# A change to a kernel

A Trainium2 kernel in raw Bass. Each change is traced through the code before it is run; then its result is given, and at the end why.

## The inputs

From the reference program:

~~~python
kernel_name = 'mk_gps_d1_gnn_r8_7035f7'
~~~

The reference program's inputs, by name, type and shape:

~~~text
x: float32 [6250, 256]
src: int32 [100000]
dst: int32 [100000]
edge_type_8: int32 [100000]
L0_gnn_bases: float32 [2, 30, 256, 256]
L0_gnn_coeffs: float32 [2, 8, 30]
L0_gnn_self_loops: float32 [2, 256, 256]
L0_mix_wq: float32 [256, 256]
L0_mix_bq: float32 [256]
L0_mix_wk: float32 [256, 256]
L0_mix_bk: float32 [256]
L0_mix_wv: float32 [256, 256]
L0_mix_bv: float32 [256]
L0_mix_wo: float32 [256, 256]
L0_mix_bo: float32 [256]
L0_ffn_router_w: float32 [32, 256]
L0_ffn_router_b: float32 [32]
L0_ffn_W1: float32 [32, 256, 64]
L0_ffn_b1: float32 [32, 64]
L0_ffn_W2: float32 [32, 64, 256]
L0_ffn_b2: float32 [32, 256]
~~~

## The kernel

This version passes the check below. Parts that the changes do not touch are left out, as marked.

~~~python
from contextlib import ExitStack
import numpy as np
import concourse.bass as bass
from concourse import mybir
F32 = mybir.dt.float32
F32R = mybir.dt.float32r
BF16 = mybir.dt.bfloat16
I32 = mybir.dt.int32
ALU = mybir.AluOpType
ACT = mybir.ActivationFunctionType
AX = mybir.AxisListType
ds = bass.ds
P = 128
N, D = 6250, 256
NB = -(-N // P)
NP = NB * P
LAST = N - (NB - 1) * P
H2 = D // P
NE = 100000
# ... lines 20 to 26 stand in the diff
RG = 16
FREE = 2
HALF = 2
ROW = D + 4
SKIP = 1 << 20
XS, XG = 16, 4
WARM = 116
HD = 32
E, HID = 32, 64
# ... lines 36 to 39 left out
def take(eng, sem, n=1):
    eng.wait_ge(sem, n)
    eng.sem_inc(sem, -n)
class Scope:
    def __init__(self, nc, ctx, tag):
        self.nc, self.ctx, self.tag = nc, ctx, tag
    def sb(self, name, shape, dt=F32):
        return self.ctx.enter_context(self.nc.sbuf_tensor(f"{self.tag}_{name}", shape, dt))
    def ps(self, name, shape, dt=F32):
        return self.ctx.enter_context(self.nc.psum_tensor(f"{self.tag}_{name}", shape, dt))
    def sem(self, name):
        return self.nc.alloc_semaphore(f"{self.tag}_{name}")
def blocks_in_twos(eng, step):
    step(0, 0, False)
    with eng.Fori(0, NB // 2) as i:
        step(i * 2 + 1, 1, True)
        step(i * 2 + 2, 0, True)
class Shared:
    def __init__(self, nc, ctx):
        s = Scope(nc, ctx, "g")
        self.xT = s.sb("xT", [P, H2, NP])
        self.dst = s.sb("dst", [P, NTP])
        self.idx = s.sb("idx", [P, NTP], I32)
# ... lines 63 to 68 left out
        self.dinv = s.sb("dinv", [P, NB])
        self.kvn = s.sb("kvn", [P, H2, P + P // HD])
        self.dve_own, self.scattered = s.sem("dve_own"), s.sem("scattered")
# ... lines 72 to 93 stand in the diff
    PIECE = 2048
# ... lines 95 to 102 stand in the diff
        s = Scope(nc, ctx, "pre")
        xs = s.sb("xs", [P, NB, D])
        st = s.sb("st", [P, G, 6])
# ... lines 106 to 115 stand in the diff
        bf = s.sb("bf", [P, 1])
        bi = s.sb("bi", [P, 1], I32)
        iti = s.sb("iti", [P, P], I32)
        bni = s.sb("bni", [P, NB + 1], I32)
        uio = s.sb("uio", [1, NG - RG], I32)
        ush = s.sb("ush", [1, NG - RG], I32)
        idi = s.sb("idi", [P, P], I32)
# ... lines 123 to 164 stand in the diff
                    eng.wait_ge(w_ps, 4 * (n - BUF + 1))
# ... lines 166 to 177 stand in the diff
        def _(eng):
            eng.memset(cf[:, :, :], 0.0).then_inc(cf_zero, 1)
            eng.memset(xs[:, NB - 1, :], 0.0).then_inc(x_pad, 1)
            eng.iota(idi[:, :], [[-1, P]], base=0, channel_multiplier=1).then_inc(io, 1)
            eng.iota(iti[:, :], [[1, P]], base=0, channel_multiplier=0).then_inc(io, 1)
# ... lines 183 to 188 stand in the diff
            eng.dma_start(dl[:, :], a["dst"][P - 1:P, :].to_broadcast([P, NTP])).then_inc(e_in, 16)
            eng.wait_ge(bi_ok, 1)
# ... lines 191 to 195 left out
        def _(eng):
            V = nc.vector
# ... lines 198 to 213 stand in the diff
                    ins = V.tensor_scalar(xs[:, c * G + j, :], xs[:, c * G + j, :], mv[:, c % 2, j, 0:1],
                                          sd[:, c % 2, 1, j:j + 1], ALU.subtract, ALU.mult)
                ins.then_inc(xn_ok, 1)
            def low_part(b):
                eng.wait_ge(high_ok, b + 1)
                if b >= 2:
                    eng.wait_ge(chunk_ok, NC * (b - 1))
                V.tensor_tensor(low[:, b % 2, :, :], g.xT[:, :, b * P:(b + 1) * P], high[:, b % 2, :, :],
                                ALU.subtract).then_inc(low_ok, 1)
# ... lines 223 to 229 stand in the diff
                seq(V.tensor_reduce(bf[:, :], before[:, :], AX.X, ALU.add))
                V.tensor_copy(bi[:, :], bf[:, :]).then_inc(bi_ok, 1)
                seq(V.tensor_scalar(ush[:, :], dl[0:1, TPG - 1:(NG - RG) * TPG:TPG], 7, None, ALU.logical_shift_right))
# ... lines 233 to 235 left out
            V.tensor_scalar(g.ident[:, :], idi[:, :], 0.0, None, ALU.is_equal).then_inc(const_ok, 1)
            V.memset(g.zero[:, :], 0.0)
# ... lines 238 to 252 stand in the diff
            def turn(b):
                if b % G == 0:
                    eng.wait_ge(xn_ok, b // G + 1)
                if b >= 4 and b % 2 == 0:
                    eng.wait_ge(xT_ok, b // 2 - 1)
                for h in range(H2):
                    mm = nc.tensor.transpose(pT[:, b % 4, h * P:(h + 1) * P], xs[:, b, h * P:(h + 1) * P],
                                             g.ident[:, :])
                if b % 2 or b == NB - 1:
                    mm.then_inc(xT_ps, 1)
            def weights(n):
                eng.wait_ge(bs_in[n % BUF], 64 * (n // BUF + 1))
                for q in range(4):
                    i = 4 * n + q
                    if i >= 2:
                        eng.wait_ge(w_sb, i - 1)
                    nc.tensor.matmul(psum[0:4 * R, 6 + i % 2, :], cf[:, n // NPC, :], bs[:, n % BUF, q * 512:(q + 1) * 512],
                                     start=True, stop=True).then_inc(w_ps, 1)
            def multiply(b):
# ... lines 272 to 278 stand in the diff
                            mm = nc.tensor.matmul(psum[:, n, 0:hi - lo], x[i][:, h, :], w[j][:, h, lo:hi],
# ... lines 280 to 296 stand in the diff
                eng.wait_ge(var_ok, c + 1)
                nc.scalar.activation(sd[:, c % 2, 0, :], mv[:, c % 2, :, 1], ACT.Sqrt, bias=eps[:, :]).then_inc(std_ok, 1)
            def turned(b):
                n = min(2, NB - b)
                eng.wait_ge(xT_ps, b // 2 + 1)
                nc.scalar.copy(g.xT[:, :, b * P:(b + n) * P].rearrange("p h (k n) -> p k h n", k=n),
                               pT[:, b % 4:b % 4 + n, :].rearrange("p k (h n) -> p k h n", h=H2)).then_inc(xT_ok, 1)
            def weights(n):
                if n >= 2:
                    eng.wait_ge(w_out[n % 2], 16 * (n // 2))
                for q in range(4):
                    i = 4 * n + q
                    eng.wait_ge(w_ps, i + 1)
                    nc.scalar.copy(wst[:, n % 2, q * 512:(q + 1) * 512], psum[0:4 * R, 6 + i % 2, :]).then_inc(w_sb, 1)
                eng.wait_ge(w_sb, 4 * n + 4)
# ... lines 312 to 317 stand in the diff
                    eng.wait_ge(stored[b % 2], 16 * (b // 2))
                for n, (lo, hi) in enumerate(CH):
                    eng.wait_ge(chunk_ok, NC * b + n + 1)
# ... lines 321 to 346 stand in the diff
class Aggregate:
    def __init__(self, nc, s, g, l):
# ... lines 349 to 353 left out
        self.pagg = s.ps("pagg", [P, 2, 512])
        sems = g.agg_sems
        self.pairs = s.sem("pairs")
        self.groups_in, self.gate, self.ring_ok = sems["groups_in"], sems["gate"], sems["ring_ok"]
        self.landed = [s.sem(f"landed{j}") for j in range(RG)]
        self.agg_ok, self.agg_free = sems["agg_ok"], sems["agg_free"]
# ... lines 360 to 364 left out
    def count(self, eng, between=None):
        for q in range(NG):
            eng.wait_ge(self.landed[q % RG], 16 * sum(min(TPG, NT - p * TPG) for p in range(q % RG, q + 1, RG)))
            eng.sem_inc(self.groups_in, 1)
            if between:
                between(q)
    def gather(self, eng):
        for q in range(NG):
            if q >= RG and q % FREE == 0:
                last = eng.value_load(self.g.reuse[0:1, q + FREE - 1 - RG:q + FREE - RG], min_val=2, max_val=NG + NB)
                eng.wait_ge(self.pairs, last)
                eng.sem_inc(self.gate, 1)
            for t in range(min(TPG, NT - q * TPG)):
                at = q * TPG + t
# ... lines 379 to 381 left out
    def begin(self, eng):
        eng.sem_inc(self.agg_free, 2)
        for h in range(HALF):
            eng.sem_inc(self.oh_free[h], 1)
# ... lines 386 to 403 left out
    def sum(self, eng, b, k):
        nc, g, pagg, n = self.nc, self.g, self.pagg, TPG // HALF
# ... lines 406 to 408 left out
        with eng.Fori(q0, q1 + 1) as q:
            eng.wait_ge(self.groups_in, q + 1)
            for h in range(HALF):
                take(eng, self.oh_ok[h])
                for i in range(n):
                    t = h * n + i
                    mm = nc.tensor.matmul(pagg[:, k, 0:self.width], self.oh[:, h, i, :],
                                          self.ring[:, ds(q & (RG - 1), 1), t, 0:self.width].rearrange("p o n -> p (o n)"),
                                          start=False, stop=False, skip_group_check=True)
                    if t == 0:
                        mm.then_inc(self.pairs, 1)
                    elif i == n - 1:
                        mm.then_inc(self.oh_free[h], 1)
# ... lines 422 to 438 stand in the diff
        bkv = s.sb("bkv", [P, 2 * D])
        cut = s.sb("cut", [P, 2, H2, P])
# ... lines 441 to 445 left out
        mask = s.sb("mask", [P, P])
# ... lines 447 to 452 stand in the diff
        wr_in, kv_in, zrow_ok, zeroed = (s.sem(n) for n in ("wr_in", "kv_in", "zrow_ok", "zeroed"))
        xn_ok, xT_ps, high_ok, low_ok, split_ok = (s.sem(n) for n in ("xn_ok", "xT_ps", "high_ok", "low_ok", "split_ok"))
# ... lines 455 to 461 stand in the diff
        mat = lambda name: a[name].rearrange("(h p) d -> p h d", p=P)
        block = ctx.enter_context(nc.Block())
        @block.sync
        def _(eng):
            ZT = MAXT // XS
            def zeros(q):
                if q % 12 == 6 and q // 12 < XS:
# ... lines 469 to 475 stand in the diff
            eng.dma_start(bkv[:, D:2 * D], row("L0_mix_bv")).then_inc(kv_in, 16)
# ... lines 477 to 483 stand in the diff
            agg.gather(eng)
        @block.vector
        def _(eng):
            V = nc.vector
# ... lines 488 to 496 stand in the diff
                V.scalar_tensor_tensor(out=kf[:, k, :], in0=ke[:, k, :], scalar=1.0, in1=kr[:, k, :],
                                       op0=ALU.min, op1=ALU.add).then_inc(kf_ok, 1)
            def finish(b, k):
# ... lines 500 to 508 stand in the diff
                take(eng, p_ok)
                V.tensor_tensor(kt[:, k, :], pk[:, 0:D], bkv[:, 0:D], ALU.add).then_inc(kt_ok, 1)
                V.tensor_tensor(vb[:, k, :, 0:P], pk[:, D:2 * D].rearrange("p (h n) -> p h n", h=H2),
                                bkv[:, D:2 * D].rearrange("p (h n) -> p h n", h=H2), ALU.add).then_inc(p_free, 1)
# ... lines 513 to 519 stand in the diff
            eng.sem_inc(p_free, 1)
            agg.begin(eng)
            V.memset(zrow[:, :], 0.0).then_inc(zrow_ok, 1)
            eng.wait_ge(zrow_ok, 1)
            V.memset(zrow[:, D:D + 1].bitcast(I32), SKIP).then_inc(zrow_ok, 1)
# ... lines 525 to 529 left out
            for h in range(H2):
# ... lines 531 to 539 stand in the diff
            for h in range(H2):
                V.tensor_tensor(g.kvn[:, h, 0:P], pkv[:, h * D:h * D + P], mask[:, :], ALU.mult)
                ins = V.tensor_copy(ksum[:, h:h + 1], pkv[:, h * D + P:h * D + P + 1])
            seq(ins)
            for h in range(H2):
                ins = V.tensor_scalar(g.kvn[:, h, P:], mask[:, 0:P:HD], ksum[:, h:h + 1], None, ALU.mult)
# ... lines 546 to 553 stand in the diff
                mm.then_inc(p_ok, 1)
            def outer(k, last=False):
                take(eng, kf_ok)
                n = LAST if last else P
                for h in range(H2):
                    mm = nc.tensor.matmul(pkv[:, h * D:h * D + P + 2], kf[0:n, k, h * P:(h + 1) * P], vb[0:n, k, h, :],
                                          start=False, stop=(last and h == H2 - 1), skip_group_check=True)
                if last:
                    mm.then_inc(kv_done, 1)
            def multiply():
                take(eng, low_ok)
                x, w = (high, low), (whigh, wlow)
                for n in range(2 * W):
                    take(eng, chunk_free)
                    for h in range(H2):
                        for i, j in ((0, 0), (0, 1), (1, 0)):
                            mm = nc.tensor.matmul(pm[:, n % W, 0:CW], x[i][:, h, :], w[j][:, h, n * CW:(n + 1) * CW],
# ... lines 571 to 576 stand in the diff
                    outer(1 - k)
                    multiply()
                take(eng, xn_ok)
                for h in range(H2):
# ... lines 581 to 587 stand in the diff
            outer((NB - 1) % 2, last=True)
            multiply()
# ... lines 590 to 598 stand in the diff
                    take(eng, chunk_ok)
                    ins = nc.scalar.copy(rows[:, k, n * CW:(n + 1) * CW], pm[:, n % W, 0:CW])
                    ins.then_inc(chunk_free if n < 2 * W - 1 else rows_ok, 1)
# ... lines 602 to 613 stand in the diff
                nc.scalar.activation(ke[:, k, :], kt[:, k, :], ACT.Exp)
                nc.scalar.activation(kr[:, k, :], kt[:, k, :], ACT.Relu).then_inc(er_ok, 1)
# ... lines 616 to 637 stand in the diff
        rw = s.sb("rw", [P, H2, E])
# ... lines 639 to 642 left out
        wo = s.sb("wo", [P, H2, D])
        bo = s.sb("bo", [P, D])
        bq = s.sb("bq", [P, H2])
        cut = s.sb("cut", [P, H2, P])
# ... lines 647 to 649 left out
        pT = s.ps("pT", [P, 2 * H2, P])
        pq = s.ps("pq", [P, 512])
        pnd = s.ps("pnd", [P, 2, 512])
# ... lines 653 to 659 stand in the diff
        mat = lambda name: a[name].rearrange("(h p) d -> p h d", p=P)
        block = ctx.enter_context(nc.Block())
        def steps(eng, step):
# ... lines 663 to 667 left out
            for n in range(4 + (NB - 10) // 2 * 2, END + 1):
                step(n, n % 2, lambda lag, n=n: 0 <= n + lag < NB)
        @block.sync
        def _(eng):
# ... lines 672 to 677 stand in the diff
        @block.gpsimd
# ... lines 679 to 682 left out
        def _(eng):
# ... lines 684 to 689 left out
            def step(n, k, there):
# ... lines 691 to 695 left out
                if feature:
                    take(eng, grown)
                    ins = V.scalar_tensor_tensor(out=qf[:, k, :, :], in0=qe[:, j, :, :], scalar=1.0, in1=qr[:, j, :, :],
                                                 op0=ALU.min, op1=ALU.add)
                if attended:
                    both = pnd[:, j, 0:H2 * (P + C)].rearrange("p (h w) -> p h w", h=H2)
# ... lines 702 to 723 stand in the diff
                                          .to_broadcast([P, H2, C, HD]), ALU.mult)
# ... lines 725 to 732 left out
            V.memset(r.x2[:, :, D + 3:ROW], 0.0)
# ... lines 734 to 740 stand in the diff
        def _(eng):
            def step(n, k, there):
                j = 1 - k
                if there(0):
                    agg.sum(eng, n, k)
                if there(3) or there(1) or there(-2):
# ... lines 747 to 754 stand in the diff
                            mm = nc.tensor.transpose(pT[:, at + h, :], src[:, j, h * P:(h + 1) * P], g.ident[:, :])
                if there(0) and not there(3):
                    mm.then_inc(projected, 1)
                if there(-3):
                    for h in range(H2):
                        mm = nc.tensor.matmul(pq[:, D:D + E], turned[:, H2 + h, :], rw[:, h, :], start=(h == 0), stop=(h == H2 - 1))
                if there(5):
                    for o in range(H2):
                        for h in range(H2):
                            mm = nc.tensor.matmul(pq[:, o * P:(o + 1) * P], wq[:, h, o * P:(o + 1) * P], cut[:, h, :],
                                                  start=(h == 0), stop=(h == H2 - 1))
                mm.then_inc(queried, 1)
                if there(3):
                    for h in range(H2):
                        mm = nc.tensor.matmul(pnd[:, k, h * (P + C):(h + 1) * (P + C)], qf[:, j, h, :], g.kvn[:, h, :],
# ... lines 770 to 776 stand in the diff
        def _(eng):
            def cut_of(n):
                return nc.scalar.copy(cut[:, :, :], g.xT[:, :, ds(n * P, P)])
            def step(n, k, there):
                take(eng, queried)
                if there(5):
                    for h in range(H2):
                        nc.scalar.activation(qe[:, k, h, :], pq[:, h * P:(h + 1) * P], ACT.Exp, bias=bq[:, h:h + 1])
                        ins = nc.scalar.activation(qr[:, k, h, :], pq[:, h * P:(h + 1) * P], ACT.Relu, bias=bq[:, h:h + 1])
                    ins.then_inc(grown, 1)
                if there(-3):
                    ins = nc.scalar.copy(r.lg[:, ds((n - 3) * E, E)], pq[:, D:D + E])
                lo, hi = (0 if there(1) else H2), (2 * H2 if there(-2) else H2)
                if lo < hi:
                    ins = nc.scalar.copy(turned[:, lo:hi, :], pT[:, lo:hi, :])
                if there(6):
                    ins = cut_of(n + 6)
                if not isinstance(n, int) or n < END:
# ... lines 795 to 803 stand in the diff
class Routed:
    def __init__(self, s):
        self.x2 = s.sb("x2", [P, NB, ROW])
        self.lg = s.sb("lg", [P, NB * E])
def experts(nc, g, a, r, out):
    with ExitStack() as ctx:
# ... lines 810 to 829 left out
        xb = flat[:, 0:XS * ROW].rearrange("p (t d) -> p t d", d=ROW)
        w1 = s.sb("w1", [P, E, H2 * HID + 1])
        w2 = s.sb("w2", [HID + 1, E, D])
        ws = s.sb("ws", [P, 4, H2 * HID + 1])
        xf = s.sb("xf", [P, 8, D])
        xT = flat[:, XS * ROW:XS * ROW + 2 * D].rearrange("p (k h n) -> p k h n", k=2, h=H2)
# ... lines 836 to 838 left out
        pT, ph, py = psum[:, 0:2, :], psum[0:HID, 2:4, :], psum[:, 4:6, :]
# ... lines 840 to 842 left out
        nearly, eps_ok, std_ok = (s.sem(n) for n in ("nearly", "eps_ok", "std_ok"))
        dve_own, scattered = g.dve_own, g.scattered
        xf_ok, xT_ps, xT_ok, h_ps, h_ok, y_ps, y_ok, bank_ok = (s.sem(n) for n in (
            "xf_ok", "xT_ps", "xT_ok", "h_ps", "h_ok", "y_ps", "y_ok", "bank_ok"))
        x_in = [s.sem(f"x_in{k}") for k in range(XS // XG)]
# ... lines 848 to 889 left out
            def turn(t):
                for h in range(H2):
                    mm = nc.tensor.transpose(pT[:, t % 2, h * P:(h + 1) * P], xf[:, t % 8, h * P:(h + 1) * P], g.ident[:, :])
                mm.then_inc(xT_ps, 1)
# ... lines 894 to 938 left out
            def norm(t):
                if t % XG == 0:
                    eng.wait_ge(x_in[t % XS // XG], 16 * (t // XS + 1))
                if t >= 8:
                    eng.wait_ge(xT_ps, t - 7)
                x = xb[:, t % XS, :]
                V.tensor_scalar(xf[:, t % 8, :], x[:, 0:D], x[:, D + 1:D + 2], x[:, D + 2:D + 3],
                                ALU.subtract, ALU.mult).then_inc(xf_ok, 1)
# ... lines 947 to 1008 left out
            def turned(t):
                if t % XG == 0:
                    of.append(experts_of(eng, t))
                if t >= 2:
                    eng.wait_ge(h_ps, t - 1)
                nc.scalar.copy(ws[:, t % 4, :].unsqueeze(1), w1[:, ds(of[-1][t % XG], 1), :])
                eng.wait_ge(xT_ps, t + 1)
                nc.scalar.copy(xT[:, t % 2, :, :], pT[:, t % 2, 0:D].rearrange("p (h n) -> p h n", h=H2)).then_inc(xT_ok, 1)
# ... lines 1017 to 1076 left out
~~~

## The check

Each version is built for the chip and then run in the instruction-level simulator with its race detector on. The run must end, and the outputs must be finite and agree with the reference within bounds. A version can fail by a data race, a semaphore race, a deadlock, NaN or inf, wrong values, a read of memory that it has not written, or a refusal by the build. The simulator fills memory that was never written with NaN and refuses most reads of bytes that still belong to an earlier tile. The race detector takes semaphore waits and drains, with what follows from them, as order. Queue order serves between TensorE's matmuls and transposes, except in the row-tile case below; on another engine it does not order a compute instruction's write after an earlier compute instruction's read, whatever the distance. It also counts as data races, when nothing orders them, two engines on one PSUM bank and 32-partition quadrant, reads included; two matmuls from different row tiles of one tiling mode into one bank and quadrant; and two Pool instructions in which different Q7 cores both read or both write the same 16 partitions, the cores being counted from each operand's start partition. A wait on an engine's compute instruction covers its earlier compute instructions. Most reads of SBUF or PSUM bytes last written under another tensor's name are refused, padding included.

## Change 1, to the kernel above

~~~diff
--- before.py
+++ after.py
@@ -20,7 +20,6 @@
 NT = -(-NE // P)
 R = 8
 NBASE = 30
-RW = R + 1
 TPG = 4
 NG = -(-NT // TPG)
 NTP = NG * TPG
@@ -72,22 +71,21 @@
         self.agg_sems = {n: s.sem(n) for n in ("groups_in", "gate", "ring_ok", "agg_ok", "agg_free",
                                                *(f"oh_ok{h}" for h in range(HALF)), *(f"oh_free{h}" for h in range(HALF)))}
         dram = lambda name, shape, dt: nc.dram_tensor(name, shape, dt).ap()
-        self.table = [dram(f"table{l}", (NP * RW, D), F32) for l in range(2)]
+        self.table = [dram(f"table{l}", (NP * R, D), F32) for l in range(2)]
+        self.x1T = dram("x1T", (NP, D), F32)
         self.wrel = dram("wrel", (2 * 4 * R, D * D // 4), F32)
         self.bounds = dram("bounds", (P,), I32)
         self.bucket = dram("bucket", (MAXT * P, ROW), F32)
 def by_input(ap):
     return ap.rearrange("r (p o) -> p r o", p=D // 4)
-def load_weights(eng, g, a, wr, l, sem):
-    for h in range(H2):
-        for j in range(2):
-            at = (l * 4 + 2 * h + j) * R
-            eng.dma_start(wr[j * (P // 2):(j + 1) * (P // 2), h, 0:R * D].rearrange("p (r o) -> p r o", r=R),
-                          by_input(g.wrel[at:at + R, :])).then_inc(sem, 16)
-    eng.dma_start(wr[:, :, R * D:], a["L0_gnn_self_loops"][l].rearrange("(h p) o -> p h o", p=P)).then_inc(sem, 16)
-WEIGHTS_IN = 16 * 5
+def load_weights(eng, g, wr, l, sem, lo=0, hi=D // 4):
+    for q in range(4):
+        at, p = (l * 4 + q) * R, q % 2 * (P // 2)
+        eng.dma_start(wr[p + lo:p + hi, q // 2, :].rearrange("p (r o) -> p r o", r=R),
+                      by_input(g.wrel[at:at + R, :])[lo:hi, :, :]).then_inc(sem, 16)
+WEIGHTS_IN = 16 * 4
 def table_rows(g, l, b):
-    return g.table[l][ds(b * (P * RW), P * RW), :].rearrange("(p r) d -> p (r d)", r=RW)
+    return g.table[l][ds(b * (P * R), P * R), :].rearrange("(p r) d -> p (r d)", r=R)
 def startup(nc, g, a):
     G = 7
     NCH = NB // G
@@ -95,8 +93,8 @@
     NPC = D * D // 4 // PIECE
     NW = 2 * NPC
     BUF = 3
-    EARLY = NPC + 3
-    CH = [(lo, min(lo + 512, RW * D)) for lo in range(0, RW * D, 512)]
+    AHEAD = 6
+    CH = [(lo, lo + 512) for lo in range(0, R * D, 512)]
     NC = len(CH)
     NPAIR = (NB + 1) // 2
     with ExitStack() as ctx:
@@ -106,10 +104,8 @@
         mv = s.sb("mv", [P, 2, G, 2])
         sd = s.sb("sd", [P, 2, 2, G])
         eps = s.sb("eps", [P, 1])
-        dsti = s.sb("dsti", [P, NTP], I32)
-        eti = s.sb("eti", [P, NTP], I32)
-        srci = s.sb("srci", [P, NTP], I32)
-        dl = s.sb("dl", [P, NTP], I32)
+        edge = xs[:, 0:2 * G, :].rearrange("p b d -> p (b d)").bitcast(I32)
+        dsti, eti, srci, dl = (edge[:, k * NTP:(k + 1) * NTP] for k in range(4))
         before = s.sb("before", [P, NG - 1])
         b128i = s.sb("b128i", [P, 1], I32)
         b128 = s.sb("b128", [P, 1])
@@ -123,42 +119,35 @@
         cf = s.sb("cf", [4 * NBASE, 2, 4 * R])
         bs = s.sb("bs", [4 * NBASE, BUF, PIECE])
         wst = s.sb("wst", [4 * R, 2, PIECE])
-        rows = xs[:, :, :].rearrange("p b d -> p (b d)")[:, 0:2 * RW * D].rearrange("p (k n) -> p k n", k=2)
+        rows = s.sb("rows", [P, 2, R * D])
         high = s.sb("high", [P, 2, H2, P], F32R)
         low = s.sb("low", [P, 2, H2, P], F32R)
-        whigh = s.sb("whigh", [P, H2, RW * D], F32R)
-        wlow = s.sb("wlow", [P, H2, RW * D], F32R)
+        whigh = s.sb("whigh", [P, H2, R * D], F32R)
+        wlow = s.sb("wlow", [P, H2, R * D], F32R)
         psum = s.ps("psum", [P, 8, 512])
         pT = psum[:, 4:6, :].rearrange("p k (j n) -> p (k j) n", j=2)
         x_in = [s.sem(f"x_in{c}") for c in range(NCH)]
         x_pad, io, const_ok, e_in = (s.sem(n) for n in ("x_pad", "io", "const_ok", "e_in"))
         var_ok, std_ok, xn_ok, xT_ps, xT_ok = (s.sem(n) for n in ("var_ok", "std_ok", "xn_ok", "xT_ps", "xT_ok"))
         bi_ok, bi_out, bound_in = (s.sem(n) for n in ("bi_ok", "bi_out", "bound_in"))
-        cf_zero, cf_in, w_ps, w_sb, wr_in = (s.sem(n) for n in ("cf_zero", "cf_in", "w_ps", "w_sb", "wr_in"))
+        cf_zero, cf_in, w_ps, w_sb = (s.sem(n) for n in ("cf_zero", "cf_in", "w_ps", "w_sb"))
+        wr_in = [s.sem(f"wr_in{k}") for k in range(2)]
         bs_in = [s.sem(f"bs_in{k}") for k in range(BUF)]
         w_out = [s.sem(f"w_out{k}") for k in range(2)]
-        split_ok, high_ok, low_ok, chunk_ok, chunk_free = (s.sem(n) for n in (
-            "split_ok", "high_ok", "low_ok", "chunk_ok", "chunk_free"))
+        whigh_ok, wlow_ok, high_ok, low_ok, chunk_ok, chunk_free = (s.sem(n) for n in (
+            "whigh_ok", "wlow_ok", "high_ok", "low_ok", "chunk_ok", "chunk_free"))
         stored = [s.sem(f"stored{k}") for k in range(2)]
         dve_own = g.dve_own
         bases = [a["L0_gnn_bases"][l].rearrange("b (q i) o -> q b (i o)", q=4) for l in range(2)]
         block = ctx.enter_context(nc.Block())
         def piece_after(b):
-            return EARLY + b if EARLY + b < NW else None
+            return NPC + b if NPC + b < NW else None
         @block.sync
         def _(eng):
-            for c in range(NCH):
+            def rows_in(c):
                 full = G if c < NCH - 1 else G - 1
                 eng.dma_start(xs[:, c * G:c * G + full, :],
                               a["x"][c * G * P:(c * G + full) * P, :].rearrange("(b p) d -> p b d", p=P)).then_inc(x_in[c], 16)
-                if c == 0:
-                    eng.wait_ge(cf_zero, 1)
-                    for l in range(2):
-                        for q in range(4):
-                            eng.dma_start(cf[q * NBASE:(q + 1) * NBASE, l, q * R:(q + 1) * R],
-                                          a["L0_gnn_coeffs"][l]).then_inc(cf_in, 16)
-            eng.wait_ge(x_pad, 1)
-            eng.dma_start(xs[0:LAST, NB - 1, :], a["x"][(NB - 1) * P:N, :]).then_inc(x_in[NCH - 1], 16)
             def load(n):
                 l, c = divmod(n, NPC)
                 if n >= BUF:
@@ -166,12 +155,23 @@
                 for q in range(4):
                     eng.dma_start(bs[q * NBASE:(q + 1) * NBASE, n % BUF, :],
                                   bases[l][q, :, c * PIECE:(c + 1) * PIECE]).then_inc(bs_in[n % BUF], 16)
-            for n in range(NPC + BUF):
+            for n in range(NPC):
                 load(n)
-            for k in range(2):
-                eng.wait_ge(w_out[k], 16 * NPC // 2)
-            eng.wait_ge(xT_ps, NPAIR)
-            load_weights(eng, g, a, rows, 0, wr_in)
+                if n == BUF - 1:
+                    rows_in(0)
+                if n == BUF + 1:
+                    rows_in(1)
+            for j in range(2):
+                for k in range(2):
+                    eng.wait_ge(w_out[k], 16 * (j + 1) * NPC // 4)
+                load_weights(eng, g, rows, 0, wr_in[j], j * D // 8, (j + 1) * D // 8)
+            for n in range(NPC, NPC + BUF):
+                rows_in(n - NPC + 2)
+                load(n)
+            for c in range(2 + BUF, NCH):
+                rows_in(c)
+            eng.wait_ge(x_pad, 1)
+            eng.dma_start(xs[0:LAST, NB - 1, :], a["x"][(NB - 1) * P:N, :]).then_inc(x_in[NCH - 1], 16)
             for n in range(NPC + BUF, NW):
                 load(n)
         @block.gpsimd
@@ -183,6 +183,7 @@
             eng.iota(bni[:, :], [[P, NB + 1]], base=0, channel_multiplier=0).then_inc(io, 1)
             eng.iota(b128i[:, :], [[1, 1]], base=0, channel_multiplier=P).then_inc(io, 1)
             eng.iota(uio[:, :], [[1, NG - RG]], base=2, channel_multiplier=0).then_inc(io, 1)
+            eng.wait_ge(xT_ps, G)
             eng.dma_start(dsti[:, :], a["dst"]).then_inc(e_in, 16)
             eng.dma_start(eti[:, :], a["edge_type_8"]).then_inc(e_in, 16)
             eng.dma_start(srci[:, :], a["src"]).then_inc(e_in, 16)
@@ -198,16 +199,15 @@
             def seq(ins):
                 ins.then_inc(dve_own, 1)
                 take(eng, dve_own)
-            def norm(c):
+            def stats(c):
                 eng.wait_ge(x_in[c], 16 if c < NCH - 1 else 32)
                 for j in range(G):
                     ins = V.bn_stats(st[:, j, :], xs[:, c * G + j, :])
                 seq(ins)
-                if c >= 2:
-                    eng.wait_ge(std_ok, c - 1)
                 for j in range(G):
                     ins = V.bn_aggr(mv[:, c % 2, j, :], st[:, j, :])
                 ins.then_inc(var_ok, 1)
+            def norm(c):
                 eng.wait_ge(std_ok, c + 1)
                 seq(V.reciprocal(sd[:, c % 2, 1, :], sd[:, c % 2, 0, :]))
                 for j in range(G):
@@ -223,7 +223,7 @@
             def edges():
                 eng.wait_ge(e_in, 64)
                 V.tensor_copy(g.dst[:, :], dsti[:, :])
-                V.scalar_tensor_tensor(out=g.idx[:, :], in0=srci[:, :], scalar=float(RW), in1=eti[:, :],
+                V.scalar_tensor_tensor(out=g.idx[:, :], in0=srci[:, :], scalar=float(R), in1=eti[:, :],
                                        op0=ALU.mult, op1=ALU.add)
                 last = dl[:, TPG - 1:(NG - 1) * TPG:TPG]
                 seq(V.tensor_scalar(before[:, :], last, b128[:, 0:1], None, ALU.is_lt))
@@ -238,15 +238,20 @@
             V.tensor_copy(g.iota[:, :], iti[:, :])
             V.tensor_copy(g.blockno[:, :], bni[:, :])
             seq(V.tensor_copy(b128[:, :], b128i[:, :]))
-            for c in range(NCH):
+            for c in range(2):
+                stats(c)
                 norm(c)
-            for h in range(H2):
-                eng.wait_ge(split_ok, h + 1)
-                ins = V.tensor_tensor(wlow[:, h, :], rows[:, h, :], whigh[:, h, :], ALU.subtract)
-            ins.then_inc(split_ok, 1)
-            for b in range(NB):
+            for n, (lo, hi) in enumerate(CH):
+                eng.wait_ge(whigh_ok, n + 1)
+                V.tensor_tensor(wlow[:, :, lo:hi], rows[:, :, lo:hi], whigh[:, :, lo:hi], ALU.subtract).then_inc(wlow_ok, 1)
+                if n == 0:
+                    low_part(0)
+            for b in range(1, NB):
                 low_part(b)
-                if b == 2:
+                c, late = divmod(b - 1, 2)
+                if c + 2 < NCH:
+                    norm(c + 2) if late else stats(c + 2)
+                elif c + 2 == NCH and not late:
                     edges()
         @block.tensor
         def _(eng):
@@ -272,7 +277,9 @@
                 eng.wait_ge(low_ok, b + 1)
                 x, w = (high[:, b % 2, :, :], low[:, b % 2, :, :]), (whigh, wlow)
                 for n, (lo, hi) in enumerate(CH):
-                    if b >= 1:
+                    if b == 0:
+                        eng.wait_ge(wlow_ok, n + 1)
+                    else:
                         eng.wait_ge(chunk_free, NC * (b - 1) + n + 1)
                     for h in range(H2):
                         for i, j in ((0, 0), (0, 1), (1, 0)):
@@ -280,17 +287,17 @@
                                                   start=(h == i + j == 0), stop=(h == H2 - 1 and i == 1))
                     mm.then_inc(chunk_ok, 1)
             eng.wait_ge(const_ok, 1)
-            for b in range(NB):
+            eng.wait_ge(cf_in, 128)
+            for n in range(NPC):
+                weights(n)
+            for b in range(AHEAD):
                 turn(b)
-            eng.wait_ge(cf_in, 128)
-            for n in range(EARLY):
-                weights(n)
-            eng.wait_ge(xT_ok, NPAIR)
-            eng.wait_ge(split_ok, H2 + 1)
             for b in range(NB):
                 multiply(b)
                 if piece_after(b) is not None:
                     weights(piece_after(b))
+                if b + AHEAD < NB:
+                    turn(b + AHEAD)
         @block.scalar
         def _(eng):
             def root(c):
@@ -312,6 +319,7 @@
                 l, c = divmod(n, NPC)
                 eng.dma_start(g.wrel[l * 4 * R:(l + 1) * 4 * R, c * PIECE:(c + 1) * PIECE], wst[:, n % 2, :]).then_inc(w_out[n % 2], 16)
             def high_part(b):
+                eng.wait_ge(xT_ok, b // 2 + 1)
                 nc.scalar.copy(high[:, b % 2, :, :], g.xT[:, :, b * P:(b + 1) * P]).then_inc(high_ok, 1)
             def store(b):
                 if b >= 2:
@@ -321,26 +329,33 @@
                     nc.scalar.copy(rows[:, b % 2, lo:hi], psum[:, n, 0:hi - lo]).then_inc(chunk_free, 1)
                 eng.wait_ge(chunk_free, NC * (b + 1))
                 eng.dma_start(table_rows(g, 0, b), rows[:, b % 2, :]).then_inc(stored[b % 2], 16)
-            root(0)
-            for b in range(0, NB, 2):
-                if b // G + 1 < NCH and (b + 2) // G > b // G:
-                    root(b // G + 1)
-                turned(b)
+            eng.wait_ge(cf_zero, 1)
+            for l in range(2):
+                for q in range(4):
+                    eng.dma_start(cf[q * NBASE:(q + 1) * NBASE, l, q * R:(q + 1) * R], a["L0_gnn_coeffs"][l]).then_inc(cf_in, 16)
             for n in range(NPC):
                 weights(n)
-            eng.wait_ge(xT_ok, NPAIR)
+                if n == NPC // 2:
+                    root(0)
+            root(1)
+            for b in range(0, AHEAD, 2):
+                turned(b)
             high_part(0)
-            eng.wait_ge(wr_in, WEIGHTS_IN)
-            for h in range(H2):
-                nc.scalar.copy(whigh[:, h, :], rows[:, h, :]).then_inc(split_ok, 1)
-            for n in range(NPC, EARLY):
-                weights(n)
+            for j in range(2):
+                eng.wait_ge(wr_in[j], WEIGHTS_IN)
+            for lo, hi in CH:
+                nc.scalar.copy(whigh[:, :, lo:hi], rows[:, :, lo:hi]).then_inc(whigh_ok, 1)
+            eng.wait_ge(wlow_ok, NC)
             for b in range(NB):
                 if b + 1 < NB:
                     high_part(b + 1)
                 store(b)
                 if piece_after(b) is not None:
                     weights(piece_after(b))
+                if b % 2 == 0 and b // 2 + 2 < NCH:
+                    root(b // 2 + 2)
+                if b + AHEAD < NB and ((b + AHEAD) % 2 or b + AHEAD == NB - 1):
+                    turned((b + AHEAD) // 2 * 2)
             for k in range(2):
                 eng.wait_ge(stored[k], 16 * ((NB + 1 - k) // 2))
                 eng.wait_ge(w_out[k], 16 * NW // 2)
@@ -422,17 +437,19 @@
         nc.tensor.matmul(pagg[:, k, 0:2], g.zero[:, :], g.zero[:, 0:2], start=False, stop=True,
                          skip_group_check=True).then_inc(self.agg_ok, 1)
 def gnn_first(nc, g, a):
-    W = 3
-    CW = RW * D // (2 * W)
+    W = 2
+    CW = R * D // (2 * W)
     with ExitStack() as ctx:
         s = Scope(nc, ctx, "gnn0")
         agg = Aggregate(nc, s, g, 0)
-        rows = s.sb("rows", [P, 2, RW * D])
-        whigh = s.sb("whigh", [P, H2, RW * D], F32R)
-        wlow = s.sb("wlow", [P, H2, RW * D], F32R)
+        rows = s.sb("rows", [P, 2, R * D])
+        whigh = s.sb("whigh", [P, H2, R * D], F32R)
+        wlow = s.sb("wlow", [P, H2, R * D], F32R)
         high = s.sb("high", [P, H2, P], F32R)
         low = s.sb("low", [P, H2, P], F32R)
-        own = s.sb("own", [P, 2, D])
+        ws = s.sb("ws", [P, H2, D])
+        own = s.sb("own", [P, D])
+        x1T = s.sb("x1T", [P, 2, H2, P])
         xn = s.sb("xn", [P, D])
         dm = s.sb("dm", [P, 1])
         wkv = s.sb("wkv", [P, H2, 2 * D])
@@ -447,6 +464,7 @@
         ksum = s.sb("ksum", [P, H2])
         zrow = s.sb("zrow", [P, ROW])
         pm = s.ps("pm", [P, W, 512])
+        po = s.ps("po", [P, 512])
         pT = s.ps("pT", [P, 512])
         pk = s.ps("pk", [P, 512])
         pkv = s.ps("pkv", [P, 512])
@@ -455,7 +473,8 @@
         chunk_ok, chunk_free, rows_ok = (s.sem(n) for n in ("chunk_ok", "chunk_free", "rows_ok"))
         cut_ok, p_ok, p_free, kt_ok, er_ok, kf_ok, kv_done = (s.sem(n) for n in (
             "cut_ok", "p_ok", "p_free", "kt_ok", "er_ok", "kf_ok", "kv_done"))
-        own_in = [s.sem(f"own_in{k}") for k in range(2)]
+        own_ps, own_ok, x1T_ok = (s.sem(n) for n in ("own_ps", "own_ok", "x1T_ok"))
+        kept = [s.sem(f"kept{k}") for k in range(2)]
         stored = [s.sem(f"stored{k}") for k in range(2)]
         dve_own = g.dve_own
         row = lambda name: a[name].rearrange("(o d) -> o d", o=1).to_broadcast([P, D])
@@ -469,7 +488,8 @@
                     c = q // 12
                     eng.dma_start(g.bucket[c * ZT * P:(c + 1) * ZT * P, :].rearrange("(t p) d -> p t d", p=P),
                                   zrow[:, :].unsqueeze(1).to_broadcast([P, ZT, ROW])).then_inc(zeroed, 16)
-            load_weights(eng, g, a, rows, 1, wr_in)
+            load_weights(eng, g, rows, 1, wr_in)
+            eng.dma_start(ws[:, :, :], a["L0_gnn_self_loops"][0].rearrange("(h p) o -> p h o", p=P)).then_inc(kv_in, 16)
             eng.dma_start(wkv[:, :, 0:D], mat("L0_mix_wk")).then_inc(kv_in, 16)
             eng.dma_start(wkv[:, :, D:2 * D], mat("L0_mix_wv")).then_inc(kv_in, 16)
             eng.dma_start(bkv[:, 0:D], row("L0_mix_bk")).then_inc(kv_in, 16)
@@ -477,7 +497,7 @@
             eng.wait_ge(zrow_ok, 2)
             agg.count(eng, zeros)
             eng.wait_ge(zeroed, 16 * XS)
-            eng.wait_ge(kv_in, 64)
+            eng.wait_ge(kv_in, 80)
             eng.wait_ge(wr_in, WEIGHTS_IN)
         @block.gpsimd
         def _(eng):
@@ -488,9 +508,9 @@
             def seq(ins):
                 ins.then_inc(dve_own, 1)
                 take(eng, dve_own)
-            def low_part():
+            def low_part(k):
                 take(eng, high_ok)
-                V.tensor_tensor(low[:, :, :], pT[:, 0:D].rearrange("p (h n) -> p h n", h=H2), high[:, :, :],
+                V.tensor_tensor(low[:, :, :], x1T[:, k, :, :], high[:, :, :],
                                 ALU.subtract).then_inc(low_ok, 1)
             def keys(k):
                 take(eng, er_ok)
@@ -500,9 +520,9 @@
                 take(eng, agg.agg_ok)
                 seq(V.tensor_scalar(dm[:, :], agg.pagg[:, k, D:D + 1], 1.0, None, ALU.max))
                 seq(V.reciprocal(g.dinv[:, ds(b, 1)], dm[:, :]))
-                take(eng, own_in[k], 16)
+                take(eng, own_ok)
                 seq(V.scalar_tensor_tensor(out=xn[:, :], in0=agg.pagg[:, k, 0:D], scalar=g.dinv[:, ds(b, 1)],
-                                           in1=own[:, k, :], op0=ALU.mult, op1=ALU.add))
+                                           in1=own[:, :], op0=ALU.mult, op1=ALU.add))
                 eng.sem_inc(agg.agg_free, 1)
                 V.tensor_scalar(xn[:, :], xn[:, :], 0.0, None, ALU.max).then_inc(xn_ok, 1)
             def front(k):
@@ -513,7 +533,7 @@
             def step(b, k, prev):
                 agg.onehots(eng, b, seq)
                 if prev:
-                    low_part()
+                    low_part(1 - k)
                     keys(1 - k)
                 finish(b, k)
                 front(k)
@@ -531,9 +551,9 @@
                 eng.wait_ge(split_ok, h + 1)
                 ins = V.tensor_tensor(wlow[:, h, :], rows[:, h, :], whigh[:, h, :], ALU.subtract)
             ins.then_inc(split_ok, 1)
-            eng.wait_ge(kv_in, 64)
+            eng.wait_ge(kv_in, 80)
             blocks_in_twos(eng, step)
-            low_part()
+            low_part((NB - 1) % 2)
             keys((NB - 1) % 2)
             agg.end(eng)
             eng.wait_ge(kv_done, 1)
@@ -546,8 +566,12 @@
             seq(ins)
         @block.tensor
         def _(eng):
+            def own(k):
+                take(eng, cut_ok)
+                for h in range(H2):
+                    mm = nc.tensor.matmul(po[:, 0:D], cut[:, k, h, :], ws[:, h, :], start=(h == 0), stop=(h == H2 - 1))
+                mm.then_inc(own_ps, 1)
             def project(k):
-                take(eng, cut_ok)
                 take(eng, p_free)
                 for h in range(H2):
                     mm = nc.tensor.matmul(pk[:, :], cut[:, k, h, :], wkv[:, h, :], start=(h == 0), stop=(h == H2 - 1))
@@ -571,6 +595,7 @@
                                                   start=(h == i + j == 0), stop=(h == H2 - 1 and i == 1))
                     mm.then_inc(chunk_ok, 1)
             def step(b, k, prev):
+                own(k)
                 agg.sum(eng, b, k)
                 project(k)
                 if prev:
@@ -581,7 +606,7 @@
                     mm = nc.tensor.transpose(pT[:, h * P:(h + 1) * P], xn[:, h * P:(h + 1) * P], g.ident[:, :])
                 mm.then_inc(xT_ps, 1)
             take(eng, agg.ring_ok)
-            eng.wait_ge(kv_in, 64)
+            eng.wait_ge(kv_in, 80)
             eng.wait_ge(split_ok, H2 + 1)
             nc.tensor.matmul(pkv[:, 0:2], g.zero[:, :], g.zero[:, 0:2], start=True, stop=False, skip_group_check=True)
             blocks_in_twos(eng, step)
@@ -590,9 +615,19 @@
             eng.sem_inc(agg.groups_in, -NG)
         @block.scalar
         def _(eng):
-            def high_part():
+            def high_part(k):
+                take(eng, kept[k], 16)
                 take(eng, xT_ps)
-                nc.scalar.copy(high[:, :, :], pT[:, 0:D].rearrange("p (h n) -> p h n", h=H2)).then_inc(high_ok, 1)
+                nc.scalar.copy(x1T[:, k, :, :], pT[:, 0:D].rearrange("p (h n) -> p h n", h=H2)).then_inc(x1T_ok, 1)
+                take(eng, x1T_ok)
+                nc.scalar.copy(high[:, :, :], x1T[:, k, :, :]).then_inc(high_ok, 1)
+            def keep(b, k):
+                eng.dma_start(g.x1T[ds(b * P, P), :], x1T[:, k, :, :].rearrange("p h n -> p (h n)")).then_inc(kept[k], 16)
+            def own_part():
+                take(eng, own_ps)
+                nc.scalar.copy(own[:, :], po[:, 0:D]).then_inc(own_ok, 1)
+            def cut_part(b, k):
+                nc.scalar.copy(cut[:, k, :, :], g.xT[:, :, ds(b * P, P)]).then_inc(cut_ok, 1)
             def store(b, k):
                 take(eng, stored[k], 16)
                 for n in range(2 * W):
@@ -602,12 +637,14 @@
                 take(eng, rows_ok)
                 eng.sem_inc(chunk_free, 1)
                 eng.dma_start(table_rows(g, 1, b), rows[:, k, :]).then_inc(stored[k], 16)
-            def step(b, k, prev):
+            def step(b, k, prev, more=True):
                 if prev:
-                    high_part()
-                nc.scalar.copy(cut[:, k, :, :], g.xT[:, :, ds(b * P, P)]).then_inc(cut_ok, 1)
-                mine = g.table[0][ds(b * (P * RW), P * RW), :].rearrange("(p r) d -> p r d", r=RW)
-                eng.dma_start(own[:, k, :], mine[:, R, :]).then_inc(own_in[k], 16)
+                    high_part(1 - k)
+                own_part()
+                if more:
+                    cut_part(b + 1, 1 - k)
+                if prev:
+                    keep(b - 1, 1 - k)
                 if prev:
                     store(b - 1, 1 - k)
                 take(eng, kt_ok)
@@ -616,22 +653,30 @@
             eng.sem_inc(chunk_free, W)
             for k in range(2):
                 eng.sem_inc(stored[k], 16)
+                eng.sem_inc(kept[k], 16)
             eng.wait_ge(wr_in, WEIGHTS_IN)
             for h in range(H2):
                 nc.scalar.copy(whigh[:, h, :], rows[:, h, :]).then_inc(split_ok, 1)
-            blocks_in_twos(eng, step)
-            high_part()
+            cut_part(0, 0)
+            step(0, 0, False)
+            with eng.Fori(0, NB // 2 - 1) as i:
+                step(i * 2 + 1, 1, True)
+                step(i * 2 + 2, 0, True)
+            step(NB - 2, 1, True)
+            step(NB - 1, 0, True, more=False)
+            high_part((NB - 1) % 2)
             store(NB - 1, (NB - 1) % 2)
+            keep(NB - 1, (NB - 1) % 2)
             for k in range(2):
                 eng.wait_ge(stored[k], 16)
+                eng.wait_ge(kept[k], 16)
 def gnn_second(nc, g, a, r):
     with ExitStack() as ctx:
         s = Scope(nc, ctx, "gnn1")
         agg = Aggregate(nc, s, g, 1)
-        own = s.sb("own", [P, 2, D])
+        x1T = s.sb("x1T", [P, 2, H2, P])
+        ws = s.sb("ws", [P, H2, D])
         xb = s.sb("xb", [P, 2, D])
-        sm = s.sb("sm", [P, D])
-        xbo = s.sb("xbo", [P, D])
         xf = s.sb("xf", [P, 2, D])
         on = s.sb("on", [P, 2, D])
         turned = s.sb("turned", [P, 2 * H2, P])
@@ -653,7 +698,7 @@
         po = s.ps("po", [P, 2, 512])
         q_in, load, node_ok = (s.sem(n) for n in ("q_in", "load", "node_ok"))
         projected, queried, grown, copied, normed = (s.sem(n) for n in ("projected", "queried", "grown", "copied", "normed"))
-        own_in = [s.sem(f"own_in{k}") for k in range(2)]
+        xb_in, x1T_in = ([s.sem(f"{n}{k}") for k in range(2)] for n in ("xb_in", "x1T_in"))
         dve_own = g.dve_own
         FIRST, END = -5, NB + 2
         C = P // HD
@@ -672,6 +717,7 @@
             eng.dma_start(wq[:, :, :], mat("L0_mix_wq")).then_inc(q_in, 16)
             eng.dma_start(bq[:, :], a["L0_mix_bq"]).then_inc(q_in, 16)
             eng.dma_start(wo[:, :, :], mat("L0_mix_wo")).then_inc(load, 16)
+            eng.dma_start(ws[:, :, :], a["L0_gnn_self_loops"][1].rearrange("(h p) o -> p h o", p=P)).then_inc(load, 16)
             eng.dma_start(bo[:, :], a["L0_mix_bo"].rearrange("(o d) -> o d", o=1).to_broadcast([P, D])).then_inc(load, 16)
             eng.dma_start(rw[:, :, :], a["L0_ffn_router_w"].rearrange("(h p) e -> p h e", p=P)).then_inc(load, 16)
             agg.count(eng)
@@ -702,22 +748,21 @@
                     ins = V.tensor_scalar(rden[:, 0, :].rearrange("p (h c) -> p h c", h=H2), both[:, :, P:P + C], 1e-6, None, ALU.add)
                 if total:
                     take(eng, agg.agg_ok)
-                    take(eng, own_in[j], 32)
-                    V.scalar_tensor_tensor(out=sm[:, :], in0=agg.pagg[:, j, 0:D], scalar=g.dinv[:, ds(n - 1, 1)],
-                                           in1=own[:, j, :], op0=ALU.mult, op1=ALU.add)
-                    ins = V.tensor_tensor(xbo[:, :], xb[:, j, :], bo[:, :], ALU.add)
+                    take(eng, xb_in[j], 16)
+                    ins = V.tensor_tensor(xb[:, j, :], xb[:, j, :], bo[:, :], ALU.add)
                 if attended or total:
                     seq(ins)
                 if attended:
                     ins = V.reciprocal(rden[:, 1, :], rden[:, 0, :])
                 if total:
-                    eng.sem_inc(agg.agg_free, 1)
-                    ins = V.tensor_tensor(sm[:, :], sm[:, :], xbo[:, :], ALU.add)
+                    ins = V.scalar_tensor_tensor(out=xb[:, j, :], in0=agg.pagg[:, j, 0:D], scalar=g.dinv[:, ds(n - 1, 1)],
+                                                 in1=xb[:, j, :], op0=ALU.mult, op1=ALU.add)
                 if attended or total:
                     seq(ins)
                 if total:
+                    eng.sem_inc(agg.agg_free, 1)
                     x2 = r.x2[:, ds(n - 1, 1), 0:D].rearrange("p o d -> p (o d)")
-                    ins = V.tensor_tensor(x2, sm[:, :], po[:, j, 0:D], ALU.add)
+                    ins = V.tensor_tensor(x2, xb[:, j, :], po[:, j, 0:D], ALU.add)
                 if attended:
                     ins = V.tensor_tensor(heads(on[:, k, :].rearrange("p (h w) -> p h w", h=H2)), heads(both[:, :, 0:P]),
                                           rden[:, 1, :].rearrange("p (h c) -> p h c", h=H2).unsqueeze(3)
@@ -734,7 +779,7 @@
             eng.wait_ge(node_ok, 1)
             V.tensor_copy(r.x2[:, :, D:D + 1].bitcast(I32), nodei[:, :].unsqueeze(2))
             agg.begin(eng)
-            eng.wait_ge(load, 48)
+            eng.wait_ge(load, 64)
             steps(eng, step)
             agg.end(eng)
         @block.tensor
@@ -747,8 +792,11 @@
                     take(eng, normed)
                 take(eng, copied)
                 if there(0):
+                    take(eng, x1T_in[k], 16)
                     for h in range(H2):
-                        mm = nc.tensor.matmul(po[:, k, 0:D], turned[:, h, :], wo[:, h, :], start=(h == 0), stop=(h == H2 - 1))
+                        nc.tensor.matmul(po[:, k, 0:D], turned[:, h, :], wo[:, h, :], start=(h == 0), stop=False)
+                    for h in range(H2):
+                        mm = nc.tensor.matmul(po[:, k, 0:D], x1T[:, k, h, :], ws[:, h, :], start=False, stop=(h == H2 - 1))
                 for lag, src, at in ((1, on, 0), (-2, xf, H2)):
                     if there(lag):
                         for h in range(H2):
@@ -770,7 +818,7 @@
                                               start=True, stop=True)
                     mm.then_inc(projected, 1)
             eng.wait_ge(q_in, 32)
-            eng.wait_ge(load, 48)
+            eng.wait_ge(load, 64)
             steps(eng, step)
             eng.sem_inc(agg.groups_in, -NG)
         @block.scalar
@@ -795,9 +843,9 @@
                     ins.then_inc(copied, 1)
                 if there(0):
                     rows = LAST if isinstance(n, int) and n == NB - 1 else P
-                    mine = g.table[1][ds(n * (P * RW), P * RW), :].rearrange("(p r) d -> p r d", r=RW)
-                    eng.dma_start(own[:, k, :], mine[:, R, :]).then_inc(own_in[k], 16)
-                    eng.dma_start(xb[0:rows, k, :], a["x"][ds(n * P, rows), :]).then_inc(own_in[k], 16)
+                    eng.dma_start(xb[0:rows, k, :], a["x"][ds(n * P, rows), :]).then_inc(xb_in[k], 16)
+                if there(1):
+                    eng.dma_start(x1T[:, 1 - k, :, :].rearrange("p h n -> p (h n)"), g.x1T[ds((n + 1) * P, P), :]).then_inc(x1T_in[1 - k], 16)
             cut_of(0).then_inc(copied, 1)
             eng.wait_ge(q_in, 32)
             steps(eng, step)
~~~

### Trace

1. Hunks in order.
- Constants: `RW` goes. Tables have NP*R rows; DRAM `x1T` is new; `load_weights` loads four quarters with a partition range; `WEIGHTS_IN` is 64.
- Startup buffers: four chunks `CH`, `AHEAD`, `edge` aliased on `xs[:, 0:14]`, own `rows`, smaller `whigh`/`wlow`, lists and names of semaphores.
- Startup sync: reordered loads, two half weight loads. Pool: `wait_ge(xT_ps, G)`. Vector: `stats`/`norm` split, chunked `wlow`, interleaved low parts. Tensor: weights first, turns six ahead. Scalar: coefficient DMAs, interleaved `root` and `turned`.
- gnn_first: W=2, CW=512, bank `po`, `ws`, single `own`, `x1T`, semaphores `own_ps`, `own_ok`, `x1T_ok`, `kept`; peeled scalar loop.
- gnn_second: `x1T`, `ws`, in-place `xb`; `own`, `sm`, `xbo` gone; `load` 64.

2. Space. Startup: rows +16384, four edge tiles -4*784*4 = -12544, whigh/wlow -4096: net -256 bytes. gnn_first: -6144 -1024 +2048 +2048 = -3072. gnn_second: -2048 -2048 +2048 +2048 = 0. gnn_first PSUM banks: pagg 2, pm 2, po, pT, pk, pkv = 8. All fit where the old ones did.

3. Does the `edge` alias hit live rows? NT=782, NG=196, NTP=784; 4*784=3136 words against 14*256=3584. The Pool waits for `xT_ps` 7; increments come at odd b, so the seventh is block 13. Blocks 0 to 13 are then transposed, and `turn(7)` waited for `xn_ok` 2, so Vector's statistics and normalising of chunks 0 and 1 are covered. Nobody reads those blocks of xs later. The bytes are written and read under the name xs. Closed.

4. Can that wait deadlock? NCH=7; `edges()` falls at b=11 (c=5, not late). `turn(13)` follows `multiply(7)`, which needs low part 7 only. `turn(12)` needs `xT_ok` 5; `turned(8)` is in scalar iteration 3. No cycle.

5. Weight halves. NPC=8, a piece is 2048 columns = 8 input rows. j=0 takes rows 0:32, pieces 0 to 3; both `w_out` at 32 mean pieces 0,2 and 1,3. Could piece 4 fill the count early? Scalar `weights(n)` waits `w_out[n % 2]` at 16*(n//2) before the next issue, so one DMA per semaphore is in flight. The second half waits 64. Quarter q lands on partitions q%2*64 of half q//2, as before. Each `wr_in[j]` reaches 64.

6. rows reuse: `store(0)` overwrites the loaded weights. Scalar waits `wlow_ok` 4; each Vector subtraction waited for `whigh_ok`, so both engines' reads are finished, including Scalar's own. The PE waits `wlow_ok` n+1 for chunk n at b=0. Ordered.

7. Statistics. `stats(c)` dropped its `std_ok` wait. It runs after `norm(c-1)`, which waited for `std_ok` c, stronger than c-1. The `seq` after `bn_stats` covers Vector's earlier reads of mv; the reciprocal's `seq` in norm(c-1) covers `bn_aggr(c-1)` reading st. Closed.

8. Interleave cycle? Scalar iteration 0 ends with `root(2)`, waiting for `var_ok` 3 from stats(2) at Vector b=1. That follows low_part(1), whose high part came at the start of scalar iteration 0. norm(2) at b=2 gets its root. Middle: root(4) at scalar 4, stats(4) at b=5, high_part(5) already issued. Last: root(6) at 8, stats(6) at 9, norm(6) at 10; turn(42) is at b=36. `weights(8)` needs load(8), which waits `w_ps` 24, long met. x_in[6] gets 32. No cycle.

9. Startup PSUM. R*D=2048 gives chunks on banks 0-3; pT is banks 4,5 and weights 6,7. A pair of blocks fills one bank; even turn(b) waits `xT_ok` b//2-1, so the PE fills the other bank than the one under copy. The last, turn(48) at b=42, matches `turned(48)` with n=1. high_part(b+1) at scalar b needs a pair turned by then: turned(b+5) comes in each odd iteration b, and three pairs come up front. No collision.

10. high/low reuse: high_part(b+1) follows store(b-1)'s wait for `chunk_ok` 4b, all reads of multiply(b-1). low_part(b) waits 4(b-1). Both safe.

11. Table indexing: idx = src*8+type; `table_rows` stores 8 rows a node. They agree. The gather's own lines are left out.

12. gnn_first `po`: own(b+1) takes `cut_ok`, incremented by `cut_part(b+1)`, issued after Scalar's own_part(b) copy of po; a wait on it covers the earlier copy. `own` is rewritten in step b+1, after `take(eng, kt_ok)` of step b, which follows finish(b) on Vector. Closed.

13. `cut[1-k]` is overwritten in step b. project(b-1) read it, but high_part had taken `xT_ps` of b-1, later on the PE. For b=0 nothing was there. project's missing `cut_ok` take is made by own. Closed.

14. gnn_first x1T: high_part takes `kept[k]` 16 (primed), so the DMA of two blocks earlier is complete; Vector's older low_part is behind a taken `kt_ok`. Scalar waits `x1T_ok` before reading and before the keep DMA. pT's next transpose comes after multiply took `low_ok`, behind the copy. low's old PE reads precede `xT_ps`. The last keeps, 47 and 48, are both waited for.

15. Scalar loop: i=0..22 gives steps 1..46, then 47 and 48; largest cut index in the loop is 47. The other engines run 24 pairs, 1..48. Counts match. DMAs on `kv_in` are five: 80. pm: two credits, four chunks, banks alternating; each credit returns after a copy.

16. gnn_second x1T: step n loads node n+1 into slot 1-k; step -1 loads node 0 into slot 0, and step 0 takes `x1T_in[0]`. Step 47 loads node 48. Overwrite of slot 1-k follows `take(eng, queried)` of step n, after the PE's step n-1 matmuls. `load` has four DMAs: 64. The po group starts once, continues with False and stops at the last matmul; lhsT is [feature, node], as saved.

17. In-place xb: the final add now reads xb late. Can Scalar's DMA for node n overwrite xb[k] while Vector's step n-1 still reads it? `agg_free` is raised before that add, so it does not help. But the PE at step n takes `normed` when there(3), there(1) or there(-2); for n=2..48 one holds. The line raising `normed` is not printed. The transpose of xf[j] for node n-2 must wait for Vector step n-1, where xf is made from that same x2, so the add comes earlier on Vector. At n=2 and in the middle this holds too. `queried` then carries the order to Scalar.

18. Arithmetic: x+bo, then agg*dinv added, then po = attention plus self-loop: the old sum. `seq` stands between dependent steps. The add takes one PSUM input; so does the fused one. Padding rows of the last block hold finite leftovers, outside N. `agg_free` now follows the read of pagg.

19. No fault found. The riskiest access is the late read of `xb` in the x2 add against the next load, closed by `normed` and then `take(eng, queried)`, with the increment itself unprinted. Next is the edge alias, closed by `eng.wait_ge(xT_ps, G)`. The forecast is a pass.

Verdict before the run: it passes the check (chance of passing: 83 in 100).

### Result

The version passed the check. It also gave the right result on a Trainium2 chip.

## Why change 1 passed

A near version failed with a data race:

~~~text
PsumBankConflict: PSUM bank conflict (core 0): DVE READ(gnn0_pT) and the earlier Activation READ(gnn0_pT) both use PSUM bank 5, partitions 0-31, and nothing orders them: the earlier instruction is Activation instruction #427 and engine DVE is only synchronized with Activation instructions through #426.
Prior Instruction I-7657 : ACT TensorCopy out=[dt.float32@gnn0_x1T_set:[[512, 128], [1, 256]]] in=[dt.float32@gnn0_pT_set:[[512, 128], [1, 256]]]  update:S[gnn0_x1T_ok]++1
[cut]
~~~

From that version to this one:

~~~diff
--- before.py
+++ after.py
@@ -509,7 +509,7 @@
                 ins.then_inc(dve_own, 1)
                 take(eng, dve_own)
-            def low_part():
+            def low_part(k):
                 take(eng, high_ok)
-                V.tensor_tensor(low[:, :, :], pT[:, 0:D].rearrange("p (h n) -> p h n", h=H2), high[:, :, :],
+                V.tensor_tensor(low[:, :, :], x1T[:, k, :, :], high[:, :, :],
                                 ALU.subtract).then_inc(low_ok, 1)
             def keys(k):
@@ -534,5 +534,5 @@
                 agg.onehots(eng, b, seq)
                 if prev:
-                    low_part()
+                    low_part(1 - k)
                     keys(1 - k)
                 finish(b, k)
@@ -554,5 +554,5 @@
             eng.wait_ge(kv_in, 80)
             blocks_in_twos(eng, step)
-            low_part()
+            low_part((NB - 1) % 2)
             keys((NB - 1) % 2)
             agg.end(eng)
@@ -617,10 +617,10 @@
         def _(eng):
             def high_part(k):
+                take(eng, kept[k], 16)
                 take(eng, xT_ps)
-                nc.scalar.copy(high[:, :, :], pT[:, 0:D].rearrange("p (h n) -> p h n", h=H2)).then_inc(high_ok, 1)
-                take(eng, kept[k], 16)
                 nc.scalar.copy(x1T[:, k, :, :], pT[:, 0:D].rearrange("p (h n) -> p h n", h=H2)).then_inc(x1T_ok, 1)
+                take(eng, x1T_ok)
+                nc.scalar.copy(high[:, :, :], x1T[:, k, :, :]).then_inc(high_ok, 1)
             def keep(b, k):
-                take(eng, x1T_ok)
                 eng.dma_start(g.x1T[ds(b * P, P), :], x1T[:, k, :, :].rearrange("p h n -> p (h n)")).then_inc(kept[k], 16)
             def own_part():
~~~

The easiest place to break was `pT` in `gnn_first`, which now feeds `x1T`, `high` and `low`.

In the near version Scalar copied `pT` to `high` and raised `high_ok`. It then took `kept[k]` and copied `pT` again into `x1T`. Vector's `low_part` took only `high_ok`, then read `pT`. The message fits: the earlier instruction, #427 (I-7657), is the `x1T` copy that updates `x1T_ok`, while DVE is synchronized only through #426, likely the `high` copy. Both use bank 5, partitions 0-31.

The deciding rule is in the check and the message, and the Trainium skill's PSUM page agrees: two engines on one bank and quadrant collide, reads against reads included.

Here Scalar alone reads `pT`. It fills `x1T`, does `take(eng, x1T_ok)`, and copies `high` from `x1T`; Vector uses `V.tensor_tensor(low[:, :, :], x1T[:, k, :, :], high[:, :, :],`. The `high_ok` wait covers both Scalar copies, and two engines reading SBUF `x1T` is no bank conflict. `take(eng, kept[k], 16)` keeps the older DMA read ahead of the overwrite.

The kernel before the change read `pT` on both engines too, but Scalar read it once, before `high_ok`.

The trace in hindsight. The forecast was right. Step 14 carried the decisive region: it orders the `x1T` copy, the keep DMA and the next transpose. It never says that Vector's read moved from `pT` to `x1T`, so the two-engine bank risk was not tested.

Step 4 is false where it says `multiply(7)` "needs low part 7 only": it also waits for `chunk_free` 25 to 28. These come from `store(6)`, so no cycle follows.

Step 17 rests on left-out lines, the raise of `normed` and the making of `xf`. The simulator pass settles that doubt for the checker, and the correct chip run found no wrong result. Step 11 leaves the gather's lines open in the same way.

To carry over. When a change adds a second Scalar copy out of a PSUM tile that Vector also reads, check that Vector's wait covers the last Scalar read of that bank and quadrant, or that Vector reads an SBUF copy instead.
